# A change to a kernel

A Trainium2 kernel in raw Bass. Each change is traced through the code before it is run; then its result is given, and at the end why.

## The inputs

From the reference program:

~~~python
kernel_name = 'mk_conv_seq_d1_conv_nchw256_r4_8aa79f'
~~~

The reference program's inputs, by name, type and shape:

~~~text
x: float32 [16, 64, 16, 16]
L0_conv_norm1_g: float32 [64]
L0_conv_norm1_b: float32 [64]
L0_conv_in_w: float32 [192, 64]
L0_conv_in_b: float32 [192]
L0_conv_out_w: float32 [64, 64]
L0_conv_out_b: float32 [64]
L0_conv_proj_w: float32 [64, 64]
L0_conv_proj_b: float32 [64]
L0_conv_norm2_g: float32 [64]
L0_conv_norm2_b: float32 [64]
L0_conv_fc1_w: float32 [256, 64]
L0_conv_fc1_b: float32 [256]
L0_conv_fc2_w: float32 [64, 256]
L0_conv_fc2_b: float32 [64]
~~~

## The kernel

This version passes the check below. Parts that the changes do not touch are left out, as marked.

~~~python
from contextlib import ExitStack
import numpy as np
import concourse.bass as bass
from concourse import mybir
F32 = mybir.dt.float32
F32R = mybir.dt.float32r
ALU = mybir.AluOpType
ACT = mybir.ActivationFunctionType
AX = mybir.AxisListType
B, C, HH, WW = 16, 64, 16, 16
WIN, SHIFT = 8, 4
HEADS = 8
D = C // HEADS
HIDDEN = 4 * C
EPS = 1e-6
P = 128
TOK = HH * WW
TILES = B // 2
L = WIN * WIN
PAIRS = TOK // L
BLK = TOK // P
GRP = BLK * 2
M2 = HIDDEN // P
STEP = 2 * TOK
STEPS = TILES // 2
ALL = TILES * TOK
MASK_SPLIT = 5
NV = 12
G1, B1, BQ, BV, OUTB, PROJB, G2, B2, FC2B, FC1B = 0, 1, 2, 4, 5, 6, 7, 8, 9, 10
NM = 12
EARLY = P + NM + NV + 3 * C
LATE = HIDDEN + M2 * C + 3 * P
def swin_block_kernel(nc, x_tok_d, x_ch_d, early_d, late_d, out_d):
    ctx = ExitStack()
    with ctx:
        def sb(name, shape, dtype=F32):
            return ctx.enter_context(nc.sbuf_tensor(name, shape, dtype))
        def bank(name):
            return ctx.enter_context(nc.psum_tensor(name, [P, 512], F32))
        def sem(name):
            return ctx.enter_context(nc.semaphore(name))
        x_tok = sb("x_tok", [P, ALL])
        x_ch = sb("x_ch", [P, ALL])
        early = sb("early", [P, EARLY])
        late = sb("late", [P, LATE])
        ident = early[:, 0:P]
        half_mask = early[:, P:P + 2]
        head_mask = early[:, P + 2:P + 2 + HEADS]
        row_mask = early[:, P + 10:P + 12]
        vec = early[:, P + NM:P + NM + NV]
        w_in_t = early[:, P + NM + NV:EARLY]
        w_fc1_t = late[:, 0:HIDDEN]
        w_fc2_t = late[:, HIDDEN:HIDDEN + M2 * C]
# ... lines 54 to 56 left out
        w_qk = sb("w_qk", [P, 2, P])
        w_v = sb("w_v", [P, P])
        b_qk = sb("b_qk", [P, 3])
        b_v = sb("b_v", [P, 1])
        w_out = sb("w_out", [P, 2, C])
# ... lines 62 to 74 left out
        minus_half = sb("minus_half", [P, GRP])
        xhat = sb("xhat", [P, 2, TOK])
        zhat = sb("zhat", [P, 2, TOK])
        xn = sb("xn", [P, 2, TOK])
        q_bd = sb("q_bd", [P, 2, PAIRS, P])
        k_ch = sb("k_ch", [P, 2, TOK])
        k_mask = sb("k_mask", [P, 2, PAIRS, HEADS, L])
        v_z = sb("v_z", [P, 2, PAIRS, P])
        row_max = sb("row_max", [P, 2, HEADS], F32R)
        minus_ident = sb("minus_ident", [P, P], F32R)
        probs = sb("probs", [P, 2, 512])
        probs_t = sb("probs_t", [P, 2, 512])
        row_sum = sb("row_sum", [P, 2, PAIRS, HEADS])
        recip = sb("recip", [P, PAIRS * HEADS])
        recip_x = sb("recip_x", [P, PAIRS * HEADS, 2 * D])
        recip_t = sb("recip_t", [P, 512])
        attn = sb("attn", [P, PAIRS, 2, L])
        y_all = sb("y_all", [P, ALL])
        z_all = sb("z_all", [P, 2, ALL], F32R)
        hidden = sb("hidden", [P, 2, 4, STEP])
        result = sb("result", [P, 2, STEP])
        ps_s = [bank("ps_s0"), bank("ps_s1")]
        ps_pt = bank("ps_pt")
        ps_u = [bank("ps_u0"), bank("ps_u1")]
        ps_m0, ps_m1, ps_m2 = bank("ps_m0"), bank("ps_m1"), bank("ps_m2")
        ps_h = [ps_m0, ps_u[0], ps_s[0], ps_s[1]]
        ps_f = [ps_pt, ps_u[1]]
        early_loaded = sem("early_loaded")
# ... lines 103 to 105 left out
        buffers_set = sem("buffers_set")
# ... lines 107 to 122 left out
        qk_copied = sem("qk_copied")
        k_masked = sem("k_masked")
        k_masked_first = sem("k_masked_first")
        v_projected = sem("v_projected")
        v_copied = sem("v_copied")
        scores_done = sem("scores_done")
        max_found = sem("max_found")
        scores_shifted = sem("scores_shifted")
        probs_done = sem("probs_done")
        rows_summed = sem("rows_summed")
        probs_transposed = sem("probs_transposed")
        probs_t_copied = sem("probs_t_copied")
        values_weighed = sem("values_weighed")
        recip_done = sem("recip_done")
# ... lines 137 to 158 left out
        XTOK = [(0, 1), (1, 2), (2, 4), (4, 8)]
        def xtok_load(k):
            return next(i for i, (a, b) in enumerate(XTOK) if a <= k < b)
        def columns(s):
            n = 2 if s == STEPS - 1 else 1
            return [slice(i * STEP // n, (i + 1) * STEP // n) for i in range(n)]
        def out_bank(s, i):
            return ps_m2 if i else ps_f[s % 2]
        def tile_ok(k):
            return 0 <= k < TILES
        block = ctx.enter_context(nc.Block())
        @block.sync
        def _(sp):
            for i, (a, b) in enumerate(XTOK):
                if i == 2:
                    sp.dma_start(late[:], late_d).then_inc(late_loaded, 16)
                sp.dma_start(x_tok[:, a * TOK:b * TOK], x_tok_d[:, a * TOK:b * TOK]).then_inc(xtok_loaded[i], 16)
            sp.dma_start(x_ch[:], x_ch_d).then_inc(xch_loaded, 16)
            for s in range(STEPS):
                for i, c in enumerate(columns(s)):
                    sp.wait_ge(result_done, s + 1 + i)
                    sp.dma_start(out_d[:, s * STEP + c.start:s * STEP + c.stop],
                                 result[:, s % 2, c]).then_inc(stored[s], 16)
            for s in range(STEPS):
                sp.wait_ge(stored[s], 16 * len(columns(s)))
        @block.tensor
        def _(pe):
            def scores(k, b, p):
                if k == 0 and p % 2 == 0:
                    pe.wait_ge(k_masked, p // 2 + 1)
                    pe.wait_ge(k_masked_first, p // 2 + 1)
                if k >= 1 and p == 0:
                    pe.wait_ge(k_masked, k + 2)
                if p == 0:
                    pe.wait_ge(qk_copied, 3 * k + 3)
                if k * PAIRS + p >= 2:
                    pe.wait_ge(probs_done, k * PAIRS + p - 1)
                nc.tensor.matmul(ps_s[p % 2][:], q_bd[:, b, p, :],
                                 k_mask[:, b, p].rearrange("q h j -> q (h j)"),
                                 start=True, stop=True).then_inc(scores_done, 1)
            def shift_scores(k, b, p):
                if k * PAIRS + p == 0:
                    pe.wait_ge(minus_ident_made, 1)
                pe.wait_ge(max_found, k * PAIRS + p + 1)
                nc.tensor.matmul(ps_s[p % 2][:], minus_ident[:],
                                 row_max[:, p % 2, :].unsqueeze(2).to_broadcast([P, HEADS, L]),
                                 start=False, stop=True, skip_group_check=True).then_inc(scores_shifted, 1)
            def transpose_probs(k, b, p):
                pe.wait_ge(probs_done, k * PAIRS + p + 1)
                if k * PAIRS + p >= 1:
                    pe.wait_ge(probs_t_copied, k * PAIRS + p)
                for hp in range(4):
                    ins = nc.tensor.transpose(ps_pt[:, hp * P:(hp + 1) * P],
                                              probs[:, p % 2, hp * P:(hp + 1) * P], ident)
                ins.then_inc(probs_transposed, 1)
            def weigh_values(k, b, p):
                pe.wait_ge(probs_t_copied, k * PAIRS + p + 1)
                if p == 0:
                    pe.wait_ge(v_copied, 4 * k + 4)
                    if k >= 2:
                        pe.wait_ge(attn_done, k - 1)
                for hp in range(4):
                    ins = nc.tensor.matmul(ps_u[b][32 * hp:32 * hp + 32, p * P:(p + 1) * P],
                                           v_z[:, b, p, 32 * hp:32 * hp + 32],
                                           probs_t[:, p % 2, hp * P:(hp + 1) * P],
                                           start=True, stop=True, tile_position=(0, 32 * hp))
                ins.then_inc(values_weighed, 1)
            def x_transpose(k, b):
                pe.wait_ge(x_scaled, k + 1)
                if k >= 1:
                    pe.wait_ge(v_copied, 4 * k)
                for n in range(BLK):
                    ins = nc.tensor.transpose(ps_m0[:, n * P:(n + 1) * P],
                                              xhat[:, b, n * P:(n + 1) * P], ident)
                ins.then_inc(x_transposed, 1)
            def project_qk(k, b):
                pe.wait_ge(xn_copied, k + 1)
                for i in range(2):
                    ins = nc.tensor.matmul(ps_m0[:, i * TOK:(i + 1) * TOK], w_qk[:, i, :], xn[:, b, :],
                                           start=True, stop=True)
                ins.then_inc(qk_projected, 1)
            def project_v(k, b):
                pe.wait_ge(qk_copied, 3 * k + 3)
                for n in range(BLK):
                    ins = nc.tensor.matmul(ps_m0[:, n * P:(n + 1) * P], xn[:, b, n * P:(n + 1) * P], w_v[:],
                                           start=True, stop=True)
                ins.then_inc(v_projected, 1)
            def recip_transpose(k, b):
                pe.wait_ge(recip_expanded, k + 1)
                if k >= 2:
                    pe.wait_ge(z_low_done, 2 * k - 2)
                for p in range(PAIRS):
                    ins = nc.tensor.transpose(
                        ps_m1[:, p * P:(p + 1) * P],
                        recip_x[:, p * HEADS:(p + 1) * HEADS, :].rearrange("q h e -> q (h e)"), ident)
                ins.then_inc(recip_transposed, 1)
            def project_out(k, b):
                pe.wait_ge(attn_done, k + 1)
                if k == 0:
                    pe.wait_ge(late_weights_made, 2)
                if k >= 1:
                    pe.wait_ge(y_centred, k)
                for w in range(2):
                    ins = nc.tensor.matmul(ps_m2[C * w:C * w + C, 0:TOK], w_out[:, w, :], attn[:, :, w, :],
                                           start=True, stop=True)
                ins.then_inc(out_projected, 1)
            def y_transpose(k, b):
                pe.wait_ge(y_done, k + 1)
                for n in range(BLK):
                    ins = nc.tensor.transpose(ps_m2[:, n * P:(n + 1) * P],
                                              y_all[:, k * TOK + n * P:k * TOK + (n + 1) * P], ident)
                ins.then_inc(y_transposed, 1)
            def z_transpose(k, b):
                pe.wait_ge(y_scaled, k + 1)
                pe.wait_ge(recip_t_copied, k + 1 + tile_ok(k + 1))
                for n in range(BLK):
                    ins = nc.tensor.transpose(ps_m1[:, n * P:(n + 1) * P],
                                              zhat[:, b, n * P:(n + 1) * P], ident)
                ins.then_inc(z_transposed, 1)
            def fc1(s, ns=range(4)):
                pe.wait_ge(z_low_done, 4 * s + 4)
                if s == 0:
                    pe.wait_ge(w_fc1_made, 3)
                for n in ns:
                    w, m = n // M2, n % M2
                    if s >= 1:
                        pe.wait_ge(gelu_done, 4 * (s - 1) + n + 1)
                    for part in range(2):
                        ins = nc.tensor.matmul(ps_h[n][:], w_fc1_r[:, part, m * P:(m + 1) * P],
                                               z_all[:, w, s * STEP:(s + 1) * STEP],
                                               start=(part == 0), stop=(part == 1))
                    ins.then_inc(fc1_done, 1)
# ... lines 291 to 301 left out
            def bias_of_v():
                pe.wait_ge(late_weights_made, 5)
                for w in range(2):
                    ins = nc.tensor.matmul(ps_m2[C * w:C * w + C, C + 4:C + 5], w_out[:, w, :], b_v[:],
                                           start=True, stop=True)
                ins.then_inc(late_products_done, 1)
            def tile(t, b):
                last = t == TILES - 1
                for p in range(PAIRS):
                    nk, nb, np_ = (t, b, p + 1) if p + 1 < PAIRS else (t + 1, 1 - b, 0)
                    more = not (last and p == PAIRS - 1)
                    if more and (t, p) != (0, 0):
                        scores(nk, nb, np_)
                    if last and p == PAIRS - 1:
                        fc1(0, range(1))
                        project_out(t - 1, 1 - b)
                    transpose_probs(t, b, p)
                    if p >= 1:
                        weigh_values(t, b, p - 1)
                    elif tile_ok(t - 1):
                        weigh_values(t - 1, 1 - b, PAIRS - 1)
                    if p == 0:
                        if tile_ok(t + 1):
                            project_qk(t + 1, 1 - b)
                    if p == 1:
                        if tile_ok(t - 2):
                            y_transpose(t - 2, b)
                        if tile_ok(t - 1):
                            recip_transpose(t - 1, 1 - b)
                    if p == 2 and tile_ok(t + 1):
                        project_v(t + 1, 1 - b)
                    if p == 2 and t == 0:
                        bias_of_v()
                    if p == 3:
                        if tile_ok(t - 1) and not last:
                            project_out(t - 1, 1 - b)
                        if tile_ok(t + 2):
                            x_transpose(t + 2, b)
                        if tile_ok(t - 2):
                            z_transpose(t - 2, b)
                    if more:
                        shift_scores(nk, nb, np_)
            def warm_up(products):
                for _ in range(products):
                    nc.tensor.matmul(ps_pt[:, 0:P], zeros[:], zeros[:], start=True, stop=True)
# ... lines 347 to 361 left out
            nc.tensor.matmul(ps_m2[:, C:C + 1], proj_w_t, vec[0:C, OUTB:OUTB + 1],
                             start=True, stop=True)
            for m in range(M2):
                nc.tensor.matmul(ps_m2[:, C + 1 + m:C + 2 + m], w_fc1_t[0:C, m * P:(m + 1) * P],
                                 vec[0:C, B2:B2 + 1], start=True, stop=True)
            nc.tensor.matmul(ps_m2[:, C + 3:C + 4], w_v_x, vec[0:C, B1:B1 + 1],
                             start=True, stop=True).then_inc(late_products_done, 1)
            warm_up(4)
            scores(0, 0, 0)
            project_v(0, 0)
            scores(0, 0, 1)
            shift_scores(0, 0, 0)
            x_transpose(1, 1)
            for t in range(TILES):
                tile(t, t % 2)
            weigh_values(TILES - 1, 1, PAIRS - 1)
            y_transpose(TILES - 2, 0)
            fc1(0, range(1, 2))
            recip_transpose(TILES - 1, 1)
# ... lines 381 to 396 left out
        def _(dve):
            def bn_stats(k, b, groups, src, stats_b, stats_done):
                for n in groups:
                    nc.vector.bn_stats(stats_b[:, b, n, :], src[:, n * C:(n + 1) * C]).then_inc(stats_done, 1)
            def bn_aggr(k, b, stats_b, mv_b, stats_done, moments_done):
                dve.wait_ge(stats_done, GRP * k + GRP)
                for n in range(GRP):
                    ins = nc.vector.bn_aggr(mv_b[:, b, n, :], stats_b[:, b, n, :])
                ins.then_inc(moments_done, 1)
            def groups(ap):
                return ap.rearrange("q (n c) -> q n c", n=GRP)
            def centre(k, b, dst, src, mv_b, moments_done, centred):
                dve.wait_ge(moments_done, k + 1)
                nc.vector.tensor_tensor(groups(dst[:, b, :]), groups(src),
                                        mv_b[:, b, :, 0:1].to_broadcast([P, GRP, C]),
                                        op=ALU.subtract).then_inc(centred, 1)
            def scale(k, b, dst, rstd_b, centred, rstd_done, scaled):
                dve.wait_ge(centred, k + 1)
                dve.wait_ge(rstd_done, k + 1)
                nc.vector.tensor_tensor(groups(dst[:, b, :]), groups(dst[:, b, :]),
                                        rstd_b[:, b, :].unsqueeze(2).to_broadcast([P, GRP, C]),
                                        op=ALU.mult).then_inc(scaled, 1)
            def x_of(k):
                return x_tok[:, k * TOK:(k + 1) * TOK]
            def ln1_stats(k, b):
                dve.wait_ge(xtok_loaded[xtok_load(k)], 16)
                bn_stats(k, b, range(GRP), x_of(k), stats1, x_stats_done)
            def ln1_aggr(k, b):
                if k >= 2:
                    dve.wait_ge(x_rstd_done, k - 1)
                bn_aggr(k, b, stats1, mv1, x_stats_done, x_moments_done)
            def ln1_centre(k, b):
                if k >= 2:
                    dve.wait_ge(x_transposed, k - 1)
                centre(k, b, xhat, x_of(k), mv1, x_moments_done, x_centred)
            def ln1_scale(k, b):
                scale(k, b, xhat, rstd1, x_centred, x_rstd_done, x_scaled)
            def ln2_stats(k, b):
                dve.wait_ge(y_transposed, k + 1)
                bn_stats(k, b, range(GRP), ps_m2[:, 0:TOK], stats2, y_stats_done)
                bn_aggr(k, b, stats2, mv2, y_stats_done, y_moments_done)
            def ln2_centre(k, b):
                if k >= 2:
                    dve.wait_ge(z_transposed, k - 1)
                centre(k, b, zhat, ps_m2[:, 0:TOK], mv2, y_moments_done, y_centred)
            def ln2_scale(k, b):
                scale(k, b, zhat, rstd2, y_centred, y_rstd_done, y_scaled)
            def z_low(k, b):
                for w in range(2):
                    dve.wait_ge(z_high_done, 2 * k + w + 1)
                    nc.vector.tensor_tensor(z_all[C:P, w, k * TOK:(k + 1) * TOK], ps_m1[w * C:(w + 1) * C, 0:TOK],
                                            z_all[0:C, w, k * TOK:(k + 1) * TOK],
                                            op=ALU.subtract).then_inc(z_low_done, 1)
            def find_max(k, b, p):
                dve.wait_ge(scores_done, k * PAIRS + p + 1)
                if k * PAIRS + p >= 2:
                    dve.wait_ge(scores_shifted, k * PAIRS + p - 1)
                nc.vector.tensor_reduce(row_max[:, p % 2, :], ps_s[p % 2][:].rearrange("q (h j) -> q h j", h=HEADS),
                                        axis=AX.X, op=ALU.max).then_inc(max_found, 1)
            def sum_rows(k, b, p):
                dve.wait_ge(probs_done, k * PAIRS + p + 1)
                nc.vector.tensor_reduce(row_sum[:, b, p, :],
                                        probs[:, p % 2, :].rearrange("q (h j) -> q h j", h=HEADS),
                                        axis=AX.X, op=ALU.add).then_inc(rows_summed, 1)
            def reciprocal(k, b):
                dve.wait_ge(rows_summed, PAIRS * k + PAIRS)
                if k >= 1:
                    dve.wait_ge(recip_expanded, k)
                nc.vector.reciprocal(recip[:], row_sum[:, b].rearrange("q p h -> q (p h)")).then_inc(recip_done, 1)
            def normalise_attn(k, b):
                dve.wait_ge(values_weighed, PAIRS * k + PAIRS)
                dve.wait_ge(recip_t_copied, k + 1)
                if k >= 1:
                    dve.wait_ge(out_projected, k)
                nc.vector.tensor_tensor(attn[:].rearrange("q p w i -> q (p w i)"), ps_u[b][:], recip_t[:],
                                        op=ALU.mult).then_inc(attn_done, 1)
            def residual(k, b):
                dve.wait_ge(out_projected, k + 1)
                if k == 0:
                    dve.wait_ge(xch_loaded, 16)
                    dve.wait_ge(late_weights_made, 6)
                nc.vector.scalar_tensor_tensor(y_all[:, k * TOK:(k + 1) * TOK], ps_m2[:, 0:TOK], b_out[:, 0:1],
                                               x_ch[:, k * TOK:(k + 1) * TOK],
                                               op0=ALU.add, op1=ALU.add).then_inc(y_done, 1)
            def finish(s):
                dve.wait_ge(y_done, 2 * s + 2)
                if s >= 2:
                    dve.wait_ge(stored[s - 2], 16)
                for i, c in enumerate(columns(s)):
                    dve.wait_ge(fc2_done, s + 1 + i)
                    nc.vector.scalar_tensor_tensor(result[:, s % 2, c], out_bank(s, i)[:, c], vec[:, FC2B:FC2B + 1],
                                                   y_all[:, s * STEP + c.start:s * STEP + c.stop],
                                                   op0=ALU.add, op1=ALU.add).then_inc(result_done, 1)
            def tile(t, b):
                last = t == TILES - 1
                for p in range(PAIRS):
                    if p + 1 < PAIRS:
                        find_max(t, b, p + 1)
                    elif not last:
                        find_max(t + 1, 1 - b, 0)
                    if p == 0:
                        if tile_ok(t - 2):
                            residual(t - 2, b)
                        if tile_ok(t - 3):
                            z_low(t - 3, 1 - b)
                    if p == 2:
                        if tile_ok(t - 1):
                            normalise_attn(t - 1, 1 - b)
                        if tile_ok(t - 2):
                            ln2_centre(t - 2, b)
                    if p == 3 and tile_ok(t - 2):
                        ln2_scale(t - 2, b)
                    sum_rows(t, b, p)
                    if t == 0 and p == 1:
                        late_weights()
                    if t == 0 and p == 3:
                        late_bias()
                    if t == 1 and p == 1:
                        dve.wait_ge(late_loaded, 16)
                        split_fc1()
                    if p == 1:
                        if tile_ok(t - 2):
                            ln2_stats(t - 2, b)
                        if tile_ok(t + 2):
                            ln1_centre(t + 2, b)
                    if p == 2 and tile_ok(t + 2):
                        ln1_scale(t + 2, b)
                    if p == 3:
                        reciprocal(t, b)
                        if tile_ok(t + 3):
                            ln1_stats(t + 3, 1 - b)
                            ln1_aggr(t + 3, 1 - b)
# ... lines 529 to 539 left out
            def late_bias():
                dve.wait_ge(late_weights_made, 4)
                dve.wait_ge(late_products_done, 2)
                nc.vector.tensor_tensor(b_out[:], b_out[:], ps_m2[:, C + 4:C + 5], op=ALU.add).then_inc(late_weights_made, 1)
            def split_fc1():
                nc.vector.tensor_scalar(w_fc1[:], w_fc1_t, vec[:, G2:G2 + 1], None, op0=ALU.mult).then_inc(w_fc1_made, 1)
                dve.wait_ge(w_fc1_made, 1)
                nc.vector.tensor_copy(w_fc1_r[:, 0, :], w_fc1[:]).then_inc(w_fc1_made, 1)
                dve.wait_ge(w_fc1_made, 2)
                nc.vector.tensor_tensor(w_fc1_r[:, 1, :], w_fc1[:], w_fc1_r[:, 0, :], op=ALU.subtract).then_inc(w_fc1_made, 1)
            def mask_k_first(half):
                dve.wait_ge(qk_copied, 1)
                for h in range(MASK_SPLIT):
                    ins = nc.vector.tensor_scalar(k_mask[:, 0, 2 * half:2 * half + 2, h, :],
                                                  k_ch[:, 0, half * P:(half + 1) * P].rearrange("q (p j) -> q p j", p=2),
                                                  head_mask[:, h:h + 1], None, op0=ALU.mult)
                ins.then_inc(k_masked_first, 1)
            nc.vector.memset(zeros[:], 0.0).then_inc(zeros_set, 1)
            ln1_stats(0, 0)
            ln1_aggr(0, 0)
            ln1_centre(0, 0)
            dve.wait_ge(early_loaded, 16)
            for w in range(2):
                nc.vector.tensor_scalar(w_qk[:, :, w * C:(w + 1) * C],
                                        w_in_t[:, 0:2 * C].rearrange("q (s e) -> q s e", s=2),
                                        vec[:, G1:G1 + 1], half_mask[:, w:w + 1],
                                        op0=ALU.mult, op1=ALU.mult).then_inc(w_qkv_made, 1)
            ln1_scale(0, 0)
            for w in range(2):
                nc.vector.tensor_scalar(w_v[:].rearrange("q (h w d) -> q h w d", w=2, d=D)[:, :, w, :],
                                        w_in_t[:, 2 * C:3 * C].rearrange("q (h d) -> q h d", d=D),
                                        vec[:, G1:G1 + 1], half_mask[:, w:w + 1],
                                        op0=ALU.mult, op1=ALU.mult).then_inc(w_qkv_made, 1)
            dve.wait_ge(b_products_done, 1)
            nc.vector.tensor_tensor(b_qk[:, 0:2], ps_u[1][:, 0:2], vec[:, BQ:BQ + 2], op=ALU.add).then_inc(b_qk_made, 1)
            dve.wait_ge(b_qk_made, 1)
            nc.vector.tensor_scalar(b_qk[:, 2:3], b_qk[:, 0:1], float(D) ** -0.5, None,
                                    op0=ALU.mult).then_inc(b_qk_made, 1)
            nc.vector.tensor_scalar(minus_ident[:], ident, -1.0, None, op0=ALU.mult).then_inc(minus_ident_made, 1)
            ln1_stats(1, 1)
            ln1_aggr(1, 1)
            ln1_centre(1, 1)
            mask_k_first(0)
            ln1_scale(1, 1)
            mask_k_first(1)
            find_max(0, 0, 0)
            ln1_stats(2, 0)
            ln1_aggr(2, 0)
# ... lines 588 to 606 left out
        def _(act):
            def evacuate_xn(k, b):
                act.wait_ge(x_transposed, k + 1)
                if k >= 2:
                    act.wait_ge(v_projected, k - 1)
                nc.scalar.activation(xn[:, b, :], ps_m0[:, 0:TOK], ACT.Copy).then_inc(xn_copied, 1)
            def evacuate_k(k, b):
                act.wait_ge(qk_projected, k + 1)
                if k >= 2:
                    act.wait_ge(k_masked, k)
                nc.scalar.activation(k_ch[:, b, :], ps_m0[:, TOK:2 * TOK], ACT.Identity,
                                     bias=b_qk[:, 1:2]).then_inc(qk_copied, 1)
            def evacuate_q(k, b):
                if k >= 2:
                    act.wait_ge(scores_done, PAIRS * k - PAIRS)
                for w in range(2):
                    r = slice(C * w, C * w + C)
                    nc.scalar.activation(q_bd[r, b, :, w * L:(w + 1) * L],
                                         ps_m0[r, 0:TOK].rearrange("q (p i) -> q p i", p=PAIRS),
                                         ACT.Identity, bias=b_qk[r, 2:3], scale=float(D) ** -0.5).then_inc(qk_copied, 1)
            def evacuate_v(k, b):
                act.wait_ge(v_projected, k + 1)
                if k >= 2:
                    act.wait_ge(values_weighed, PAIRS * k - PAIRS)
                for r in range(2):
                    for u in range(2):
                        c = slice(2 * D * u, 2 * D * u + 2 * D)
                        nc.scalar.activation(
                            v_z[L * u:L * u + L, b].rearrange("q (n r) (a e) -> q r n a e", r=2, e=4 * D)[:, r, :, :, c],
                            ps_m0[L * r:L * r + L, 0:TOK].rearrange("q (n a e) -> q n a e", n=BLK, e=4 * D)[:, :, :, c],
                            ACT.Copy).then_inc(v_copied, 1)
            def exponentiate(k, b, p):
                act.wait_ge(scores_shifted, k * PAIRS + p + 1)
                if k * PAIRS + p >= 2:
                    act.wait_ge(probs_transposed, k * PAIRS + p - 1)
                    act.wait_ge(rows_summed, k * PAIRS + p - 1)
                nc.scalar.activation(probs[:, p % 2, :], ps_s[p % 2][:], ACT.Exp).then_inc(probs_done, 1)
            def evacuate_pt(k, b, p):
                act.wait_ge(probs_transposed, k * PAIRS + p + 1)
                if k * PAIRS + p >= 2:
                    act.wait_ge(values_weighed, k * PAIRS + p - 1)
                nc.scalar.activation(probs_t[:, p % 2, :], ps_pt[:], ACT.Copy).then_inc(probs_t_copied, 1)
            def evacuate_r(k, b):
                act.wait_ge(recip_transposed, k + 1)
                if k >= 1:
                    act.wait_ge(attn_done, k)
                nc.scalar.activation(recip_t[:], ps_m1[:], ACT.Copy).then_inc(recip_t_copied, 1)
            def evacuate_z(k, b):
                act.wait_ge(z_transposed, k + 1)
                for w in range(2):
                    nc.scalar.activation(z_all[0:C, w, k * TOK:(k + 1) * TOK], ps_m1[w * C:(w + 1) * C, 0:TOK],
                                         ACT.Copy).then_inc(z_high_done, 1)
            def gelu(s, ns=range(4)):
                for n in ns:
                    act.wait_ge(fc1_done, 4 * s + n + 1)
                    if s >= 2:
                        act.wait_ge(fc2_done, s - 1)
                    nc.scalar.activation(hidden[:, s % 2, n, :], ps_h[n][:], ACT.Gelu,
                                         bias=b_fc1[:, n % M2:n % M2 + 1]).then_inc(gelu_done, 1)
            def tile(t, b):
                last = t == TILES - 1
                for p in range(PAIRS):
                    evacuate_pt(t, b, p)
                    if p == 0 and tile_ok(t + 1):
                        evacuate_k(t + 1, 1 - b)
                    if p + 1 < PAIRS:
                        exponentiate(t, b, p + 1)
                    elif not last:
                        exponentiate(t + 1, 1 - b, 0)
                    if p == 1 and tile_ok(t - 1):
                        evacuate_r(t - 1, 1 - b)
                    if p == 0 and tile_ok(t + 1):
                        evacuate_q(t + 1, 1 - b)
                    if p == 2 and tile_ok(t + 1):
                        evacuate_v(t + 1, 1 - b)
                    if p == 3:
                        if tile_ok(t + 2):
                            evacuate_xn(t + 2, b)
                        if tile_ok(t - 2):
                            evacuate_z(t - 2, b)
            act.dma_start(early[:], early_d).then_inc(early_loaded, 16)
            evacuate_xn(0, 0)
            act.wait_ge(b_qk_made, 2)
            act.wait_ge(buffers_set, 3)
            evacuate_k(0, 0)
            evacuate_q(0, 0)
            evacuate_v(0, 0)
            exponentiate(0, 0, 0)
            evacuate_xn(1, 1)
            for t in range(TILES):
                tile(t, t % 2)
            act.wait_ge(late_weights_made, 3)
            gelu(0, range(1))
            evacuate_r(TILES - 1, 1)
# ... lines 701 to 708 left out
        def _(pool):
            def rstd(k, b, mv_b, var_b, rstd_b, moments_done, var_done, rstd_done):
                pool.wait_ge(moments_done, k + 1)
                nc.gpsimd.tensor_scalar(var_b[:, b, :], mv_b[:, b, :, 1], 1.0, EPS,
                                        op0=ALU.mult, op1=ALU.add).then_inc(var_done, 1)
                pool.wait_ge(var_done, k + 1)
                nc.gpsimd.tensor_tensor(rstd_b[:, b, :], var_b[:, b, :], minus_half[:],
                                        op=ALU.pow).then_inc(rstd_done, 1)
            def rstd_1(k, b):
                rstd(k, b, mv1, var1, rstd1, x_moments_done, x_var_done, x_rstd_done)
            def rstd_2(k, b):
                rstd(k, b, mv2, var2, rstd2, y_moments_done, y_var_done, y_rstd_done)
            def mask_k(k, b, pairs, heads):
                pool.wait_ge(qk_copied, 3 * k + 1)
                if k >= 2:
                    pool.wait_ge(scores_done, PAIRS * k - PAIRS)
                n = len(pairs)
                for h in heads:
                    ins = nc.gpsimd.tensor_scalar(
                        k_mask[:, b, pairs[0]:pairs[0] + n, h, :],
                        k_ch[:, b, pairs[0] * L:(pairs[0] + n) * L].rearrange("q (p j) -> q p j", p=n),
                        head_mask[:, h:h + 1], 0.0, op0=ALU.mult, op1=ALU.add)
                ins.then_inc(k_masked, 1)
            def expand_recip(k, b):
                pool.wait_ge(recip_done, k + 1)
                if k >= 1:
                    pool.wait_ge(recip_transposed, k)
                nc.gpsimd.tensor_scalar(recip_x[:], recip[:].unsqueeze(2).to_broadcast([P, PAIRS * HEADS, 2 * D]),
                                        1.0, 0.0, op0=ALU.mult, op1=ALU.add).then_inc(recip_expanded, 1)
            def tile(t, b):
                if tile_ok(t - 1):
                    expand_recip(t - 1, 1 - b)
                if tile_ok(t + 2):
                    rstd_1(t + 2, b)
                if tile_ok(t + 1):
                    mask_k(t + 1, 1 - b, range(PAIRS), range(HEADS))
                if tile_ok(t - 2):
                    rstd_2(t - 2, b)
            nc.gpsimd.memset(minus_half[:], -0.5).then_inc(buffers_set, 1)
            nc.gpsimd.memset(q_bd[:], 0.0).then_inc(buffers_set, 1)
            nc.gpsimd.memset(v_z[:], 0.0).then_inc(buffers_set, 1)
            pool.wait_ge(buffers_set, 1)
            rstd_1(0, 0)
            rstd_1(1, 1)
            pool.wait_ge(early_loaded, 16)
            mask_k(0, 0, range(0, 2), range(MASK_SPLIT, HEADS))
            mask_k(0, 0, range(2, 4), range(MASK_SPLIT, HEADS))
            for t in range(TILES):
                tile(t, t % 2)
            expand_recip(TILES - 1, 1)
            rstd_2(TILES - 2, 0)
            rstd_2(TILES - 1, 1)
def kernel(**inputs):
# ... lines 762 to 769 left out
    ident = np.eye(P, dtype=f)
    masks = np.zeros((P, NM), f)
    masks[q, q // C] = 1
    masks[q, 2 + q % C // D] = 1
    masks[q, 10 + q // D % 2] = 1
    def heads_twice(v):
        return v.reshape(-1, HEADS, 1, D).repeat(2, 2).reshape(-1, P)
    def twice(v):
        return np.concatenate([v, v], 0)
# ... lines 779 to 782 left out
    early = np.concatenate([ident, masks, vecs, twice(a["in_w"].T)], 1)
# ... lines 784 to 790 left out
    for name, v in (("x_tok_d", x_tok), ("x_ch_d", x_ch), ("early_d", early), ("late_d", late)):
        arrays[name] = np.ascontiguousarray(v)
        args.append(nc.dram_tensor(name, v.shape, mybir.dt.from_np(v.dtype), kind="ExternalInput").ap())
    args.append(nc.dram_tensor("out_d", (P, ALL), F32, kind="ExternalOutput").ap())
# ... lines 795 to 800 left out
~~~

## The check

Each version is built for the chip and then run in the instruction-level simulator with its race detector on. The run must end, and the outputs must be finite and agree with the reference within bounds. A version can fail by a data race, a semaphore race, a deadlock, NaN or inf, wrong values, a read of memory that it has not written, or a refusal by the build. The simulator fills memory that was never written with NaN and refuses most reads of bytes that still belong to an earlier tile.

## Change 1, to the kernel above

~~~diff
--- before.py
+++ after.py
@@ -24,10 +24,11 @@
 STEP = 2 * TOK
 STEPS = TILES // 2
 ALL = TILES * TOK
-MASK_SPLIT = 5
+SLOTS = 4
+MASK_SPLIT = 3
 NV = 12
 G1, B1, BQ, BV, OUTB, PROJB, G2, B2, FC2B, FC1B = 0, 1, 2, 4, 5, 6, 7, 8, 9, 10
-NM = 12
+NM = 8
 EARLY = P + NM + NV + 3 * C
 LATE = HIDDEN + M2 * C + 3 * P
 def swin_block_kernel(nc, x_tok_d, x_ch_d, early_d, late_d, out_d):
@@ -45,8 +46,8 @@
         late = sb("late", [P, LATE])
         ident = early[:, 0:P]
         half_mask = early[:, P:P + 2]
-        head_mask = early[:, P + 2:P + 2 + HEADS]
-        row_mask = early[:, P + 10:P + 12]
+        head_mask = early[:, P + 2:P + 2 + SLOTS]
+        row_mask = early[:, P + 6:P + 8]
         vec = early[:, P + NM:P + NM + NV]
         w_in_t = early[:, P + NM + NV:EARLY]
         w_fc1_t = late[:, 0:HIDDEN]
@@ -76,10 +77,10 @@
         xhat = sb("xhat", [P, 2, TOK])
         zhat = sb("zhat", [P, 2, TOK])
         xn = sb("xn", [P, 2, TOK])
-        q_bd = sb("q_bd", [P, 2, PAIRS, P])
+        q_ch = sb("q_ch", [P, 2, TOK])
         k_ch = sb("k_ch", [P, 2, TOK])
-        k_mask = sb("k_mask", [P, 2, PAIRS, HEADS, L])
-        v_z = sb("v_z", [P, 2, PAIRS, P])
+        k_mask = sb("k_mask", [P, 2, PAIRS, SLOTS, L])
+        v_z = sb("v_z", [P, 2, 2 * BLK, P])
         row_max = sb("row_max", [P, 2, HEADS], F32R)
         minus_ident = sb("minus_ident", [P, P], F32R)
         probs = sb("probs", [P, 2, 512])
@@ -88,7 +89,7 @@
         recip = sb("recip", [P, PAIRS * HEADS])
         recip_x = sb("recip_x", [P, PAIRS * HEADS, 2 * D])
         recip_t = sb("recip_t", [P, 512])
-        attn = sb("attn", [P, PAIRS, 2, L])
+        attn = sb("attn", [P, 2, BLK, 2, L])
         y_all = sb("y_all", [P, ALL])
         z_all = sb("z_all", [P, 2, ALL], F32R)
         hidden = sb("hidden", [P, 2, 4, STEP])
@@ -183,19 +184,25 @@
                 sp.wait_ge(stored[s], 16 * len(columns(s)))
         @block.tensor
         def _(pe):
-            def scores(k, b, p):
-                if k == 0 and p % 2 == 0:
-                    pe.wait_ge(k_masked, p // 2 + 1)
-                    pe.wait_ge(k_masked_first, p // 2 + 1)
-                if k >= 1 and p == 0:
-                    pe.wait_ge(k_masked, k + 2)
-                if p == 0:
-                    pe.wait_ge(qk_copied, 3 * k + 3)
-                if k * PAIRS + p >= 2:
-                    pe.wait_ge(probs_done, k * PAIRS + p - 1)
-                nc.tensor.matmul(ps_s[p % 2][:], q_bd[:, b, p, :],
-                                 k_mask[:, b, p].rearrange("q h j -> q (h j)"),
-                                 start=True, stop=True).then_inc(scores_done, 1)
+            def scores(k, b, w):
+                if k == 0 and w == 0:
+                    pe.wait_ge(k_masked_first, 1)
+                if w == 0:
+                    pe.wait_ge(k_masked, k + 1)
+                    pe.wait_ge(qk_copied, 2 * k + 2)
+                if k + w >= 1:
+                    pe.wait_ge(probs_done, k * PAIRS + 2 * w)
+                for n, hh in ((0, 0), (1, 1), (0, 1), (1, 0)):
+                    g = 2 * SLOTS * D * w + SLOTS * D * hh
+                    r = slice(g, g + SLOTS * D)
+                    for u in range(2):
+                        p = 2 * n + u
+                        ins = nc.tensor.matmul(ps_s[n][L * u:L * u + L, hh * TOK:(hh + 1) * TOK],
+                                               q_ch[r, b, p * L:(p + 1) * L],
+                                               k_mask[r, b, p].rearrange("q h j -> q (h j)"),
+                                               start=(n == hh), stop=True, skip_group_check=True,
+                                               tile_position=(g, L * u))
+                ins.then_inc(scores_done, 1)
             def shift_scores(k, b, p):
                 if k * PAIRS + p == 0:
                     pe.wait_ge(minus_ident_made, 1)
@@ -219,7 +226,7 @@
                         pe.wait_ge(attn_done, k - 1)
                 for hp in range(4):
                     ins = nc.tensor.matmul(ps_u[b][32 * hp:32 * hp + 32, p * P:(p + 1) * P],
-                                           v_z[:, b, p, 32 * hp:32 * hp + 32],
+                                           v_z[:, b, 2 * (p % 2) + p // 2, 32 * hp:32 * hp + 32],
                                            probs_t[:, p % 2, hp * P:(hp + 1) * P],
                                            start=True, stop=True, tile_position=(0, 32 * hp))
                 ins.then_inc(values_weighed, 1)
@@ -238,7 +245,7 @@
                                            start=True, stop=True)
                 ins.then_inc(qk_projected, 1)
             def project_v(k, b):
-                pe.wait_ge(qk_copied, 3 * k + 3)
+                pe.wait_ge(qk_copied, 2 * k + 2)
                 for n in range(BLK):
                     ins = nc.tensor.matmul(ps_m0[:, n * P:(n + 1) * P], xn[:, b, n * P:(n + 1) * P], w_v[:],
                                            start=True, stop=True)
@@ -258,9 +265,11 @@
                     pe.wait_ge(late_weights_made, 2)
                 if k >= 1:
                     pe.wait_ge(y_centred, k)
-                for w in range(2):
-                    ins = nc.tensor.matmul(ps_m2[C * w:C * w + C, 0:TOK], w_out[:, w, :], attn[:, :, w, :],
-                                           start=True, stop=True)
+                for u in range(2):
+                    for w in range(2):
+                        ins = nc.tensor.matmul(
+                            ps_m2[C * w:C * w + C, 0:TOK].rearrange("q (n u i) -> q n u i", n=BLK, u=2)[:, :, u, :],
+                            w_out[:, u, :], attn[:, w, :, u, :], start=True, stop=True)
                 ins.then_inc(out_projected, 1)
             def y_transpose(k, b):
                 pe.wait_ge(y_done, k + 1)
@@ -310,12 +319,12 @@
                 for p in range(PAIRS):
                     nk, nb, np_ = (t, b, p + 1) if p + 1 < PAIRS else (t + 1, 1 - b, 0)
                     more = not (last and p == PAIRS - 1)
-                    if more and (t, p) != (0, 0):
-                        scores(nk, nb, np_)
                     if last and p == PAIRS - 1:
                         fc1(0, range(1))
                         project_out(t - 1, 1 - b)
                     transpose_probs(t, b, p)
+                    if more and p % 2 == 1:
+                        scores(nk, nb, np_ // 2)
                     if p >= 1:
                         weigh_values(t, b, p - 1)
                     elif tile_ok(t - 1):
@@ -369,7 +378,6 @@
             warm_up(4)
             scores(0, 0, 0)
             project_v(0, 0)
-            scores(0, 0, 1)
             shift_scores(0, 0, 0)
             x_transpose(1, 1)
             for t in range(TILES):
@@ -448,7 +456,7 @@
                                             z_all[0:C, w, k * TOK:(k + 1) * TOK],
                                             op=ALU.subtract).then_inc(z_low_done, 1)
             def find_max(k, b, p):
-                dve.wait_ge(scores_done, k * PAIRS + p + 1)
+                dve.wait_ge(scores_done, 2 * k + p // 2 + 1)
                 if k * PAIRS + p >= 2:
                     dve.wait_ge(scores_shifted, k * PAIRS + p - 1)
                 nc.vector.tensor_reduce(row_max[:, p % 2, :], ps_s[p % 2][:].rearrange("q (h j) -> q h j", h=HEADS),
@@ -468,7 +476,7 @@
                 dve.wait_ge(recip_t_copied, k + 1)
                 if k >= 1:
                     dve.wait_ge(out_projected, k)
-                nc.vector.tensor_tensor(attn[:].rearrange("q p w i -> q (p w i)"), ps_u[b][:], recip_t[:],
+                nc.vector.tensor_tensor(attn[:].rearrange("q w n u i -> q (w n u i)"), ps_u[b][:], recip_t[:],
                                         op=ALU.mult).then_inc(attn_done, 1)
             def residual(k, b):
                 dve.wait_ge(out_projected, k + 1)
@@ -547,11 +555,11 @@
                 nc.vector.tensor_copy(w_fc1_r[:, 0, :], w_fc1[:]).then_inc(w_fc1_made, 1)
                 dve.wait_ge(w_fc1_made, 2)
                 nc.vector.tensor_tensor(w_fc1_r[:, 1, :], w_fc1[:], w_fc1_r[:, 0, :], op=ALU.subtract).then_inc(w_fc1_made, 1)
-            def mask_k_first(half):
+            def mask_k_first():
                 dve.wait_ge(qk_copied, 1)
                 for h in range(MASK_SPLIT):
-                    ins = nc.vector.tensor_scalar(k_mask[:, 0, 2 * half:2 * half + 2, h, :],
-                                                  k_ch[:, 0, half * P:(half + 1) * P].rearrange("q (p j) -> q p j", p=2),
+                    ins = nc.vector.tensor_scalar(k_mask[:, 0, :, h, :],
+                                                  k_ch[:, 0, :].rearrange("q (p j) -> q p j", p=PAIRS),
                                                   head_mask[:, h:h + 1], None, op0=ALU.mult)
                 ins.then_inc(k_masked_first, 1)
             nc.vector.memset(zeros[:], 0.0).then_inc(zeros_set, 1)
@@ -566,8 +574,7 @@
                                         op0=ALU.mult, op1=ALU.mult).then_inc(w_qkv_made, 1)
             ln1_scale(0, 0)
             for w in range(2):
-                nc.vector.tensor_scalar(w_v[:].rearrange("q (h w d) -> q h w d", w=2, d=D)[:, :, w, :],
-                                        w_in_t[:, 2 * C:3 * C].rearrange("q (h d) -> q h d", d=D),
+                nc.vector.tensor_scalar(w_v[:, w * C:(w + 1) * C], w_in_t[:, 2 * C:3 * C],
                                         vec[:, G1:G1 + 1], half_mask[:, w:w + 1],
                                         op0=ALU.mult, op1=ALU.mult).then_inc(w_qkv_made, 1)
             dve.wait_ge(b_products_done, 1)
@@ -579,9 +586,8 @@
             ln1_stats(1, 1)
             ln1_aggr(1, 1)
             ln1_centre(1, 1)
-            mask_k_first(0)
+            mask_k_first()
             ln1_scale(1, 1)
-            mask_k_first(1)
             find_max(0, 0, 0)
             ln1_stats(2, 0)
             ln1_aggr(2, 0)
@@ -618,22 +624,18 @@
                                      bias=b_qk[:, 1:2]).then_inc(qk_copied, 1)
             def evacuate_q(k, b):
                 if k >= 2:
-                    act.wait_ge(scores_done, PAIRS * k - PAIRS)
-                for w in range(2):
-                    r = slice(C * w, C * w + C)
-                    nc.scalar.activation(q_bd[r, b, :, w * L:(w + 1) * L],
-                                         ps_m0[r, 0:TOK].rearrange("q (p i) -> q p i", p=PAIRS),
-                                         ACT.Identity, bias=b_qk[r, 2:3], scale=float(D) ** -0.5).then_inc(qk_copied, 1)
+                    act.wait_ge(scores_done, 2 * k - 2)
+                nc.scalar.activation(q_ch[:, b, :], ps_m0[:, 0:TOK], ACT.Identity,
+                                     bias=b_qk[:, 2:3], scale=float(D) ** -0.5).then_inc(qk_copied, 1)
             def evacuate_v(k, b):
                 act.wait_ge(v_projected, k + 1)
                 if k >= 2:
                     act.wait_ge(values_weighed, PAIRS * k - PAIRS)
                 for r in range(2):
                     for u in range(2):
-                        c = slice(2 * D * u, 2 * D * u + 2 * D)
                         nc.scalar.activation(
-                            v_z[L * u:L * u + L, b].rearrange("q (n r) (a e) -> q r n a e", r=2, e=4 * D)[:, r, :, :, c],
-                            ps_m0[L * r:L * r + L, 0:TOK].rearrange("q (n a e) -> q n a e", n=BLK, e=4 * D)[:, :, :, c],
+                            v_z[L * u:L * u + L, b].rearrange("q g (a u r d) -> q u r g a d", a=4, u=2, r=2)[:, u, r],
+                            ps_m0[L * r:L * r + L, 0:TOK].rearrange("q (g a u d) -> q u g a d", g=2 * BLK, a=4, u=2)[:, u],
                             ACT.Copy).then_inc(v_copied, 1)
             def exponentiate(k, b, p):
                 act.wait_ge(scores_shifted, k * PAIRS + p + 1)
@@ -687,7 +689,7 @@
             act.dma_start(early[:], early_d).then_inc(early_loaded, 16)
             evacuate_xn(0, 0)
             act.wait_ge(b_qk_made, 2)
-            act.wait_ge(buffers_set, 3)
+            act.wait_ge(buffers_set, 2)
             evacuate_k(0, 0)
             evacuate_q(0, 0)
             evacuate_v(0, 0)
@@ -718,15 +720,13 @@
                 rstd(k, b, mv1, var1, rstd1, x_moments_done, x_var_done, x_rstd_done)
             def rstd_2(k, b):
                 rstd(k, b, mv2, var2, rstd2, y_moments_done, y_var_done, y_rstd_done)
-            def mask_k(k, b, pairs, heads):
-                pool.wait_ge(qk_copied, 3 * k + 1)
-                if k >= 2:
-                    pool.wait_ge(scores_done, PAIRS * k - PAIRS)
-                n = len(pairs)
+            def mask_k(k, b, heads):
+                pool.wait_ge(qk_copied, 2 * k + 1)
+                if k >= 2:
+                    pool.wait_ge(scores_done, 2 * k - 2)
                 for h in heads:
                     ins = nc.gpsimd.tensor_scalar(
-                        k_mask[:, b, pairs[0]:pairs[0] + n, h, :],
-                        k_ch[:, b, pairs[0] * L:(pairs[0] + n) * L].rearrange("q (p j) -> q p j", p=n),
+                        k_mask[:, b, :, h, :], k_ch[:, b, :].rearrange("q (p j) -> q p j", p=PAIRS),
                         head_mask[:, h:h + 1], 0.0, op0=ALU.mult, op1=ALU.add)
                 ins.then_inc(k_masked, 1)
             def expand_recip(k, b):
@@ -741,18 +741,16 @@
                 if tile_ok(t + 2):
                     rstd_1(t + 2, b)
                 if tile_ok(t + 1):
-                    mask_k(t + 1, 1 - b, range(PAIRS), range(HEADS))
+                    mask_k(t + 1, 1 - b, range(SLOTS))
                 if tile_ok(t - 2):
                     rstd_2(t - 2, b)
             nc.gpsimd.memset(minus_half[:], -0.5).then_inc(buffers_set, 1)
-            nc.gpsimd.memset(q_bd[:], 0.0).then_inc(buffers_set, 1)
             nc.gpsimd.memset(v_z[:], 0.0).then_inc(buffers_set, 1)
             pool.wait_ge(buffers_set, 1)
             rstd_1(0, 0)
             rstd_1(1, 1)
             pool.wait_ge(early_loaded, 16)
-            mask_k(0, 0, range(0, 2), range(MASK_SPLIT, HEADS))
-            mask_k(0, 0, range(2, 4), range(MASK_SPLIT, HEADS))
+            mask_k(0, 0, range(MASK_SPLIT, SLOTS))
             for t in range(TILES):
                 tile(t, t % 2)
             expand_recip(TILES - 1, 1)
@@ -770,8 +768,8 @@
     ident = np.eye(P, dtype=f)
     masks = np.zeros((P, NM), f)
     masks[q, q // C] = 1
-    masks[q, 2 + q % C // D] = 1
-    masks[q, 10 + q // D % 2] = 1
+    masks[q, 2 + q // D % SLOTS] = 1
+    masks[q, 6 + q // D % 2] = 1
     def heads_twice(v):
         return v.reshape(-1, HEADS, 1, D).repeat(2, 2).reshape(-1, P)
     def twice(v):
~~~

### Trace

1. The diff in order.
 - Constants: SLOTS=4, MASK_SPLIT 5→3, NM 12→8; `head_mask` is columns P+2..P+5, `row_mask` P+6..P+7.
 - `q_bd` becomes `q_ch [P,2,TOK]`; `k_mask` has 4 slots; `v_z` and `attn` are re-indexed.
 - `scores` becomes one call per w, with eight row-and-column-tiled matmuls into both ps_s banks, and new waits.
 - `weigh_values` gets a new v_z index; `project_v` waits 2k+2; `project_out` has four matmuls.
 - PE `tile` issues scores after transpose_probs at odd p; the prologue drops scores(0,0,1).
 - DVE: find_max wait, normalise view, mask_k_first once, w_v layout.
 - ACT: evacuate_q once, evacuate_v views, buffers_set 2.
 - Pool: mask_k counts, and the q_bd memset is gone. Host: mask columns.

2. Masks. The host writes `masks[q, 2 + q // D % SLOTS]`, columns 2..5, and `6 + q // D % 2`, columns 6..7. Columns 0..1 hold q//C. NM=8 covers all of them, and `vec` starts at P+NM on both sides. Partition q holds image q//64, head (q%64)//8, so slot = head%4 inside each group of 32 partitions. Consistent.

3. Does `scores` give the layout that find_max expects? For w=1, hh=1, g = 64+32 = 96 and r = 96..127, which is image 1, heads 4..7. k_mask[r,b,p] is [32, 4*64=256], q_ch[r,b,64 columns] gives M=64. The output goes to ps_s[n], partitions 64u.., columns 256hh... So column = head*64+j and row = (u,i), window 2n+u. With q unmasked and k masked to one head, the K=32 contraction yields that head only. The new index P is 2w+n: bank P%2 = n, w = P//2. find_max uses `ps_s[p % 2]` and `2 * k + p // 2 + 1`, which matches.

4. Are the written bits right? `start=(n == hh)`. Bank 0 gets (0,0) with start, for u=0 clearing quadrants 0-1 and for u=1 quadrants 2-3, columns 0..255. Then (0,1), without start, meets clear bits in columns 256..511 and overwrites. Bank 1 gets (1,1) with start on columns 256..511, then (1,0) overwrites 0..255. All 512 columns then have bits set in all four quadrants, so shift_scores accumulates over each. The bank-wide clear follows the Trainium skill's PSUM page.

5. Do two row tiles write one bank at once? That page says they collide. Order: A,B = (0,0) rows g, bank 0; C,D = (1,1) rows g+32, bank 1; E,F = (0,1) rows g+32, bank 0; G,H = (1,0) rows g, bank 1. E needs the same subarrays as C (rows g+32, columns 0-63), so it follows C. The Trainium skill's TensorE page states that matmuls start and end in program order, so A has ended before C ends. B is still possible beside E, but they occupy partitions 64-127 and 0-63, different quadrants. G starts after E, which follows C; against D it has different quadrants, and H starts after F, which follows D. The neighbouring transposes and weigh_values use all rows. No overlap of row tiles in a bank and quadrant follows.

6. Legality: tile_position (g, 64u) has g in {0,32,64,96}, equal to the operand start; the output starts at 0 or 64 with M=64. 256 fp32 columns fit in half a bank.

7. Who protects ps_s? scores(k,w) waits `probs_done, k * PAIRS + 2 * w`. For (0,1): 2. For (3,0): 12; (7,1): 30. Each equals all earlier exponentials, and each exponential follows its shift and find_max. Both banks are free.

8. v path. w_v columns are now w*64+head*8+d, so project_v leaves ps_m0 at n*128+w*64+..., group g=2n+w, partitions (r,j) for window 2n+r. evacuate_v writes partitions 64u (u = head parity), columns (a u r d) with strides 32,16,8,1. Both views are [64,4,4,8]. weigh_values reads `2 * (p % 2) + p // 2`; P=3 (w=1,n=1) gives 3, P=1 gives 2, P=2 gives 1, all equal to 2n+w. Columns of the other head parity stay zero from the memset. The result rows are (head, window parity, d), holding wanted values where the row's window equals the column's u.

9. Output. recip_x repeats each head over 16 rows, so recip_t matches these rows, with columns P*128+(u i). attn viewed as (w n u i) is that same order. project_out takes `w_out[:, u, :]` with attn[:, w, :, u, :], a [128,2,64] operand to [64,2,64] output at tokens n*128+u*64+i. row_mask q//D%2 picks row parity u. The four starts clear bits, not data, so the u=0 columns survive. Lines of late_weights that fill w_out are partly left out; heads_twice gives (h, 2, d) rows, in line with this. bias_of_v uses either parity with duplicated b_v, so the sum is unchanged.

10. Semaphore counts. qk_copied order is k0,q0,k1,q1: mask_k waits 2k+1, project_v and scores 2k+2. k_masked is one per tile; scores(k) waits k+1. evacuate_k(k) still waits k, which now means tile k-1 masked, more than needed. Could that deadlock? evacuate_k(t+1) needs mask_k(t), which Pool issues in tile t-1 after evacuate_k(t); and exponentiate(t,0), earlier on ACT, already depended on it. No cycle. Reuse: q_ch and k_mask of tile k wait scores_done 2k-2, which is both calls of tiles 0..k-2. The DVE part of tile 0 is ordered through k_masked_first, PE and scores_done.

11. Memsets: minus_half and v_z give two increments; `act.wait_ge(buffers_set, 2)` needs both before evacuate_v. q_ch needs no memset, since evacuate_q writes all of [:, b, :]. k_mask tile 0: DVE slots 0..2, Pool slot 3; scores(0,0) waits both.

12. Deadlock through the moved scores? Tile 0: scores(0,0) done; find_max 0; shift 0; exp 0. PE p=0: transpose 0, project_qk(1), shift 1 on max_found 2; find_max 1 needs scores_done 1, met. ACT: evacuate_pt 0, evacuate_k(1), exp 1. PE p=1: transpose 1 waits probs_done 2, then scores(0,1) with 2, then find_max 2 with scores_done 2. At p=3, transpose(0,3) waits 4, scores(1,0) waits probs_done 4, k_masked 2, qk_copied 4; exp 3 needs rows_summed 2 (DVE p=1) and find_max 3 (DVE p=2), both before the DVE blocks in find_max(1,0). In tile t, Pool reaches mask_k(t+1) after recip_done t and x_moments_done t+3, both from DVE tile t-1. evacuate_q(t+1) waits scores_done 2t, already reached.
 Last tile: t=7, p=1 issues scores(7,1) with probs_done 30; p=3 issues none. scores_done totals 16, and find_max(7,3) waits 16.

13. In the middle, t=3, p=1: PE recip_transpose(2) waits recip_expanded 3 and z_low_done 2, from DVE tile 3 p=0 ahead of find_max(3,2). That holds. Left-out tail lines (fc2 included) are not judged.

14. Forecast: no fault was found. The riskiest new access is the pair of row tiles sharing a ps_s bank, closed by the order `((0, 0), (1, 1), (0, 1), (1, 0))` with `start=(n == hh)`. A pass is expected, the residual risk being the builder's or simulator's view of that tiling and the unseen lines.

Verdict before the run: it passes the check (chance of passing: 86 in 100).

### Result

The version failed with a data race.

~~~text
PsumBankConflict: PSUM bank conflict (core 0): PE WRITE(ps_s0) and the earlier PE WRITE(ps_s0) both use PSUM bank 0, partitions 0-31, and nothing orders them: the earlier instruction is PE instruction #30 and engine PE is only synchronized with PE instructions through #20. PSUM collision: two Tensor Engine matmuls from different row tiles (stationary operands at SBUF partitions 0 and 32, tiling mode 32x64) write the same PSUM bank quadrant (partitions 0-63 and 0-63) without ordering. The PE array runs different row tiles of one tiling mode concurrently; on trn2 this is NRT error 1004 (PSUM_COLLISION) at 4 or more fp32 columns per matmul and silently wrong sums at 1-2 columns.
Prior Instruction I-112 :  PE Matmult wait:S[qk_copied]>=2 out=[dt.float32@ps_s0_set:[[512, 64], [1, 256]]] in=[dt.float32@k_mask_set:[[2048, 32], [1, 256]], dt.float32@q_ch_set:[[512, 32], [1, 64]]] start_tensor_calc=True stop_tensor_calc=True tile_size=(32, 64) tile_position=(0, 0) 
Current Instruction I-116 :  PE Matmult out=[dt.float32@ps_s0_set+256:[[512, 64], [1, 256]]] in=[dt.float32@k_mask_set+65536:[[2048, 32], [1, 256]], dt.float32@q_ch_set+16384:[[512, 32], [1, 64]]] start_tensor_calc=False stop_tensor_calc=True tile_size=(32, 64) tile_position=(32, 0) 
~~~

## Trying a fix

The message pairs I-112, the `(0, 0)` matmul of `scores(0, 0, 0)` at `u=0`, tile position (0, 0), with I-116, the `(0, 1)` matmul at `u=0`, tile position (32, 0). Both write `ps_s0` partitions 0-63, at different columns. Only matmuls of other banks or quadrants stand between them. PE is synchronized through #20, while the earlier write is #30, so queue order is all that step 5 had. The change's `tile_position=(g, L * u)` loop set this off. The same slip exists at `u=1`, in `ps_s1` between `(1, 1)` and `(1, 0)`, and for `w=1`. A completion wait between the first four and last four matmuls must order all of these. `scores_done` counts whole calls, so a separate semaphore keeps every other count intact.

~~~diff
--- before.py
+++ after.py
@@ -128,4 +128,5 @@
         v_copied = sem("v_copied")
         scores_done = sem("scores_done")
+        halves_scored = sem("halves_scored")
         max_found = sem("max_found")
         scores_shifted = sem("scores_shifted")
@@ -194,4 +195,7 @@
                     pe.wait_ge(probs_done, k * PAIRS + 2 * w)
                 for n, hh in ((0, 0), (1, 1), (0, 1), (1, 0)):
+                    if (n, hh) == (0, 1):
+                        ins.then_inc(halves_scored, 1)
+                        pe.wait_ge(halves_scored, 2 * k + w + 1)
                     g = 2 * SLOTS * D * w + SLOTS * D * hh
                     r = slice(g, g + SLOTS * D)
~~~

The increment sits on the fourth matmul, and PE waits for it before the fifth. Matmuls complete in program order, so the wait covers the first writes of both banks. Each call adds one, giving the exact count `2 * k + w + 1`, from 1 to 16. The increment precedes its wait, so no cycle arises. Later calls are already separated through `probs_done`. The remaining risk is a layout error or another conflict that the first stop hid. Chance of passing: 86 in 100.

The patched version passed the check.

The run confirms that one completion wait per call clears the conflict for both banks, both `u` halves and both `w`, and no second fault showed. The patched version was not run on a chip. The patch cures the fault. It gives up the overlap between the first four matmuls and the last four, including a little that was safe, such as `(1, 1)` beside `(0, 1)`. The four-slot masks and the rest of the change stay.

## Why change 1 failed

The deciding rule is in the Trainium skill's PSUM page: different row tiles may not write one bank and quadrant at the same time, and software has to order them. Disjoint columns do not help. Before the change, `scores` contracted over all 128 rows in one matmul per bank, so it had no row tiles that could collide.

That page measured error 1004 at 4 or more columns, and these matmuls have 256. A chip is exposed too; this exact interleaving was not run there.

The trace in hindsight. Step 5 asked the right question and drew a false conclusion from two statements that hold: "E needs the same subarrays as C (rows g+32, columns 0-63), so it follows C" and "A has ended before C ends". Together they place A's end before C's end, not before E's start. The TensorE page says that a following matmul fills while the previous one drains, and that different row tiles run concurrently, so E can enter before C has ended. Starting and ending in order is not exclusion.

The same inference carries C with G ("G starts after E, which follows C") and D with H ("H starts after F, which follows D"), and it fails there in the same way. B with F is never compared at all. Each of these pairs shares a bank and quadrants between two row tiles, so the conclusion "No overlap of row tiles in a bank and quadrant follows" is false.

Step 14 named this place as the riskiest but took the loop order as what closes it. Step 4, on the written bits, holds, and the patched version passes with those flags unchanged; right flags do not keep two row tiles from colliding.

To carry over. When a matmul is split into row tiles, list for each PSUM bank and quadrant which row tiles of one tiling mode write it; where two appear, require a semaphore wait or an explicit drain between them, and do not accept program order, matmuls in between or disjoint columns as ordering.
